# A change to a kernel

A Trainium2 kernel in raw Bass. Each change is traced through the code before it is run; then its result is given, and at the end why.

## The inputs

From the reference program:

~~~python
kernel_name = 'mk_xattn_ffn_d1_seqx_r8_0a059a'
~~~

The reference program's inputs, by name, type and shape:

~~~text
x: float32 [4, 256, 256]
ctx_1024: float32 [4, 256, 128]
L0_xattn_in_proj_w: float32 [256, 128]
L0_xattn_conv_w: float32 [256, 4]
L0_xattn_conv_b: float32 [256]
L0_xattn_x_proj_w: float32 [40, 256]
L0_xattn_dt_proj_w: float32 [256, 8]
L0_xattn_dt_proj_b: float32 [256]
L0_xattn_A_log: float32 [256, 16]
L0_xattn_D: float32 [256]
L0_ffn_Wg: float32 [256, 8]
L0_ffn_w1: float32 [8, 256, 1024]
L0_ffn_w2: float32 [8, 1024, 256]
~~~

## The kernel

This version passes the check below. Parts that the changes do not touch are left out, as marked.

~~~python
from contextlib import ExitStack
import numpy as np
import concourse.bass as bass
from concourse import mybir
F32 = mybir.dt.float32
F32R = mybir.dt.float32r
BF16 = mybir.dt.bfloat16
U32 = mybir.dt.uint32
ALU = mybir.AluOpType
ACT = mybir.ActivationFunctionType
AX = mybir.AxisListType
P = 128
B, L, DM = 4, 256, 256
DC = 128
DI, DS, TAPS, DR = 256, 16, 4, 8
EC = DI // P
T = B * L
TILES = T // P
BT = L // P
NE, TOPK, DFF = 8, 2, 1024
CAP = (5 * T * TOPK // NE + 3) // 4
SLOTS = NE * CAP
ET = (CAP + P - 1) // P
EROWS = [min(P, CAP - t * P) for t in range(ET)]
FC = DFF // P
KC = DM // P
ROW = DM + 2
# ... lines 28 to 34 stand in the diff
CEND = CBASE + BT * NE
NCONST = CEND + BT * NE
BC = 2 * DS
XPC = 2 * BC
WP = 4
FP = FC // WP
PAIRS = DS // 2
STEPS = B * PAIRS
DRING = 4
CASTS = 2
HRING = 3
SUMS = 2
SLOTS_DA = 2
# ... lines 48 to 54 stand in the diff
def c_bank(g):
    return WBANK if g == STEPS - 1 else CBANK
def cols(b):
    return slice(b * L, (b + 1) * L)
def tiles_of(b):
    return slice(b * BT, (b + 1) * BT)
def build(nc, x, ctx_t, inproj_t, xproj_t, dt_small, conv_w, chan, wg, w1, w2, consts, slot_numbers, sel,
          out):
    xe_dram = nc.dram_tensor("expert_rows", [SLOTS, ROW], F32, kind="Internal").ap()
    b_dram = nc.dram_tensor("b_rows", [B, DS, L], F32, kind="Internal").ap()
    with ExitStack() as ctx:
# ... lines 66 to 71 left out
        ch = sb("ch", [P, EC, NCH])
# ... lines 73 to 78 left out
        anegs = sb("anegs", [P, EC, DS])
# ... lines 80 to 104 left out
        slot = sb("slot", [P, TILES, TOPK])
        none0 = sb("none0", [P, BT])
        key = sb("key", [P, BT])
        sloti = sb("sloti", [P, TILES, TOPK], U32)
# ... lines 109 to 121 left out
        wdt = sm("wdt", [P, EC, DI])
        xnat = sm("xnat", [P, TILES, DM])
        zst = sm("zst", [P, TILES, DM])
        ctxs = sm("ctxs", [DC, T])
        xps = sm("xps", [P, EC, XPC])
# ... lines 127 to 129 left out
        sels = sm("sels", [XPC, BC], F32R)
        stack = sm("stack", [XPC, T], F32R)
        brow = sm("brow", [XPC, L])
        xnt = sm("xnt", [P, KC, BT * P])
        bsb = [sm(f"bsb{i}", [P, DS, L]) for i in range(2)]
        dbu = [sm(f"dbu{i}", [P, EC, 2, L]) for i in range(DRING)]
        h = [sm(f"h{i}", [P, EC, 2, L]) for i in range(HRING)]
        hc = [sm(f"hc{i}", [P, EC, 2, L]) for i in range(SUMS)]
        zs = w2raw
        conv0 = xnt
        spe, spl, spd, spt = [w1raw[:, i // 2, (i % 2) * EC * L:(i % 2 + 1) * EC * L].rearrange("p (c t) -> p c t", c=EC)
# ... lines 141 to 150 left out
        so_far = sb("so_far", [P, ET, DM])
        ps = ctx.enter_context(nc.psum_tensor("ps", [P, 8, 2 * L], F32))
        y = ps[:, YBANK, :].rearrange("p (t e) -> p t e", e=DI)
        def by_chunk(bank):
            return ps[:, bank, :].rearrange("p (c t) -> p c t", c=EC)
        def decays(r):
            return ps[:, DABANK + 2 * r:DABANK + 2 * r + 2, :]
        s = {n: ctx.enter_context(nc.semaphore(n)) for n in (
# ... lines 159 to 165 stand in the diff
            "oh_done pos_psum gates_done slots_done scattered0 scattered1 takes_done numbers_in meta_in "
            "w1hi_done w1lo_done w2hi_done w2lo_done xet_psum xthi_done xtlo_done meta_done "
            "h_psum hthi_done htlo_done o_psum o_done r_psum so_far_set so_far_in0 so_far_in1 so_far_in2 r_done res_out x1_out dve_step").split()}
        block = ctx.enter_context(nc.Block())
        @block.sync
        def _(sp):
            sp.dma_start(ctxs[:, cols(0)], ctx_t[:, cols(0)]).then_inc(s["ctx_in0"], 16)
            sp.dma_start(xps[:], xproj_t).then_inc(s["xps_in"], 16)
            sp.dma_start(xnat[:, tiles_of(0), :], x[:, tiles_of(0), :]).then_inc(s["x_in0"], 16)
            sp.dma_start(brow[0:XPC, 0:BC], sel).then_inc(s["sel_in"], 16)
            sp.dma_start(cst[:], consts).then_inc(s["small_in"], 16)
            sp.dma_start(wgs[:], wg).then_inc(s["small_in"], 16)
            sp.dma_start(ctxs[:, L:T], ctx_t[:, L:T]).then_inc(s["ctx_in"], 16)
            sp.dma_start(xnat[:, BT:TILES, :], x[:, BT:TILES, :]).then_inc(s["x_in"], 16)
            sp.dma_start(numbers[:], slot_numbers).then_inc(s["numbers_in"], 16)
            def spread_b(b):
                sp.wait_ge(s["brow_done"], b + 1)
                sp.dma_start(b_dram[b], brow[0:DS, :]).then_inc(s["brow_out"], 16)
# ... lines 184 to 186 left out
                for name, n0, n1 in (("b_lo_in", 0 if b else 2 * CASTS, PAIRS), ("b_hi_in", PAIRS, DS)):
                    sp.dma_start(bsb[b % 2][:, n0:n1, :], b_dram[b:b + 1, n0:n1, :].to_broadcast([P, n1 - n0, L])
                                 ).then_inc(s[name], 16)
            def x1_to_out(b):
                sp.wait_ge(s["x1_done"], b + 1)
                sp.dma_start(out[cols(b)].rearrange("(t p) d -> p t d", p=P), x1[:, tiles_of(b), :]
# ... lines 193 to 202 left out
            sp.wait_ge(s["delta_done"], EC * B)
# ... lines 204 to 238 left out
        def _(pool):
# ... lines 240 to 244 left out
            def z_rstd(n, tiles):
                pool.wait_ge(s["z_stats"], n)
                nc.gpsimd.tensor_scalar(vz[:, tiles], mvz[:, tiles, 1], EPS, None, ALU.add).then_inc(s["z_var"], 1)
                pool.wait_ge(s["z_var"], n)
                nc.gpsimd.tensor_tensor(rz[:, tiles], vz[:, tiles], nhalf[:, tiles], ALU.pow
                                        ).then_inc(s["z_rstd"], 1)
                pool.wait_ge(s["z_rstd"], n)
                nc.gpsimd.tensor_tensor(pmz[:, tiles], mvz[:, tiles, 0], rz[:, tiles], ALU.mult
                                        ).then_inc(s["z_mean"], 1)
                pool.wait_ge(s["z_mean"], n)
                nc.gpsimd.tensor_scalar(nmz[:, tiles], pmz[:, tiles], -1.0, None, ALU.mult
# ... lines 256 to 262 left out
            for c in range(EC):
                ins = nc.gpsimd.tensor_scalar(diagd[:, c, :], ident, ch[:, c, DSK:DSK + 1], None, ALU.mult)
            ins.then_inc(s["a_done"], 1)
            z_rstd(1, tiles_of(0))
# ... lines 267 to 270 left out
            def drive(j):
                b, p = divmod(j, PAIRS)
                pool.wait_ge(s["du_done"], b + 1)
# ... lines 274 to 279 left out
                nc.gpsimd.tensor_tensor(
                    dbu[j % DRING][:], du[:, :, None, cols(b)].to_broadcast([P, EC, 2, L]),
                    bsb[b % 2][:, None, 2 * p:2 * p + 2, :].to_broadcast([P, EC, 2, L]), ALU.mult
                ).then_inc(s["dbu_done"], 1)
            def softplus_d(b):
                pool.wait_ge(s["sp_exp"], b + 1)
                nc.gpsimd.tensor_scalar(spd, spe, 1.0, -1.0, ALU.add, ALU.add).then_inc(s["sp_d"], 1)
            def softplus_w(b):
                pool.wait_ge(s["sp_t"], b + 1)
                pool.wait_ge(s["sp_d"], b + 1)
                nc.gpsimd.tensor_tensor(spt, spt, spd, ALU.subtract).then_inc(s["sp_w"], 1)
            def softplus_delta(b):
                pool.wait_ge(s["sp_ln"], b + 1)
                pool.wait_ge(s["sp_w"], b + 1)
                nc.gpsimd.tensor_tensor(delta[:, :, cols(b)], spl, spt, ALU.add).then_inc(s["delta_done"], EC)
            def delta_u(b):
                pool.wait_ge(s["delta_done"], EC * (b + 1))
                nc.gpsimd.tensor_tensor(du[:, :, cols(b)], delta[:, :, cols(b)], u[:, :, cols(b)], ALU.mult
                                        ).then_inc(s["du_done"], 1)
            def add_x(b):
                pool.wait_ge(s["gate_done"], b + 1)
                nc.gpsimd.tensor_tensor(x1[:, tiles_of(b), :], x1[:, tiles_of(b), :], xnat[:, tiles_of(b), :], ALU.add
                                        ).then_inc(s["x1_done"], 1)
            def row_rstd(b):
                pool.wait_ge(s["ln_var"], b + 1)
                nc.gpsimd.tensor_scalar(vx[:, tiles_of(b)], mvx[:, tiles_of(b), 1], EPS, None, ALU.add
                                        ).then_inc(s["ln_eps"], 1)
                pool.wait_ge(s["ln_eps"], b + 1)
                nc.gpsimd.tensor_tensor(rx[:, tiles_of(b)], vx[:, tiles_of(b)], nhalf[:, tiles_of(b)], ALU.pow
                                        ).then_inc(s["ln_rstd"], 1)
            def send(b):
                pool.wait_ge(s["gates_done"], b + 1)
                pool.wait_ge(s["slots_done"], b + 1)
                for j in range(b * BT, (b + 1) * BT):
                    pool.wait_ge(s["xn_done"], j + 1)
                    for k in range(TOPK):
                        nc.gpsimd.indirect_dma_start(
                            xe_dram, bass.IndirectOffsetOnAxis(ap=sloti[:, j, k:k + 1], axis=0),
# ... lines 318 to 354 left out
            def fetch(e):
# ... lines 356 to 358 left out
                for t in range(ET):
                    nc.gpsimd.indirect_dma_start(
                        so_far[0:EROWS[t], t, :], None, out,
                        bass.IndirectOffsetOnAxis(ap=dst[0:EROWS[t], e * ET + t, :], axis=0),
                        bounds_check=T - 1, oob_is_err=False).then_inc(s[f"so_far_in{t}"], 16)
            def send_results(e):
                for t in range(ET):
                    pool.wait_ge(s["r_done"], ET * e + t + 1)
                    nc.gpsimd.indirect_dma_start(
                        out, bass.IndirectOffsetOnAxis(ap=dst[0:EROWS[t], e * ET + t, :], axis=0),
# ... lines 369 to 383 left out
        def _(act):
            act.dma_start(inps[:], inproj_t).then_inc(s["inp_in"], 16)
            act.dma_start(ch[:], chan).then_inc(s["ch_in"], 16)
# ... lines 387 to 389 left out
            def z_silu(tiles, scaled):
                act.wait_ge(s["z_scale"], scaled)
                for j in tiles:
                    ins = nc.scalar.activation(zs[:, j, :], xnat[:, j, :], ACT.Silu,
                                               bias=nmz[:, j:j + 1], scale=rz[:, j:j + 1])
                ins.then_inc(s["zs_done"], 1)
            def u_silu(b, bank):
                act.wait_ge(s["conv_psum"], b)
                for c in range(EC):
                    nc.scalar.activation(u[:, c, cols(b)], by_chunk(bank)[:, c, :], ACT.Silu,
                                         bias=ch[:, c, CB:CB + 1]).then_inc(s["u_done"], 1)
            def hi_rows(b):
                nc.scalar.activation(stack[:, cols(b)], ps[0:XPC, XBANK[b], 0:L], ACT.Copy).then_inc(s["hi_done"], 1)
            def b_rows(b):
                act.wait_ge(s["xp_psum"], b + 1)
                if b:
                    act.wait_ge(s["brow_out"], 16 * b)
                nc.scalar.activation(brow[0:DS, :], ps[0:DS, XBANK[b], 0:L], ACT.Copy).then_inc(s["brow_done"], 1)
            def decay_exps(b, bank):
# ... lines 409 to 416 stand in the diff
                nc.scalar.activation(spl, spe, ACT.Ln, bias=1.0).then_inc(s["sp_ln"], 1)
            def z_turned(b):
                act.wait_ge(s["zt_psum"], b + 1)
                nc.scalar.activation(zst[:, tiles_of(b), :], ps[:, WBANK, :].rearrange("p (j d) -> p j d", j=BT),
                                     ACT.Copy).then_inc(s["zt_done"], 1)
            def b_copy(j, bank):
                act.wait_ge(s["b_psum"], j + 1)
                nc.scalar.activation(bsb[0][:, 2 * j:2 * j + 2, :], by_chunk(bank), ACT.Copy
                                     ).then_inc(s["b_done"], 1)
            def decay(g):
                b, p = divmod(g, PAIRS)
                for c in range(EC):
# ... lines 429 to 432 left out
                    act.wait_ge(s["delta_done"], EC * b + c + 1)
                    for i in range(2):
                        n = 2 * p + i
                        ins = nc.scalar.activation(
                            decays(g % SLOTS_DA)[:, c, i * L + 1:(i + 1) * L],
                            delta[:, c, b * L + 1:(b + 1) * L],
                            ACT.Exp, scale=anegs[:, c, n:n + 1])
                    ins.then_inc(s["da_done"], 1)
            def x1_turned(b):
# ... lines 442 to 444 left out
                nc.scalar.activation(xnt[:], by_chunk(BBANK), ACT.Copy).then_inc(s["xt_done"], 1)
            def normalise(j):
                act.wait_ge(s["ln_scale"], j // BT + 1)
                nc.scalar.activation(xrow[:, j, :, 0:DM],
                                     x1[:, j:j + 1, :].to_broadcast([P, TOPK, DM]), ACT.Identity,
                                     bias=nmx[:, j:j + 1], scale=rx[:, j:j + 1]).then_inc(s["xn_done"], 1)
            def row_scales(b):
                act.wait_ge(s["ln_rstd"], b + 1)
                nc.scalar.activation(nrx[:, tiles_of(b)], rx[:, tiles_of(b)], ACT.Copy, scale=-1.0
                                     ).then_inc(s["ln_neg"], 1)
                act.wait_ge(s["ln_neg"], b + 1)
                for j in range(b * BT, (b + 1) * BT):
                    ins = nc.scalar.activation(nmx[:, j:j + 1], mvx[:, j, 0:1], ACT.Copy, scale=nrx[:, j:j + 1])
                ins.then_inc(s["ln_scale"], 1)
            def top_exp(b):
                act.wait_ge(s["oh_done"], b + 1)
                for j in range(b * BT, (b + 1) * BT):
                    ins = nc.scalar.activation(ntop[:, j:j + 1], top[:, j, 0:1], ACT.Copy, scale=nrx[:, j:j + 1])
                ins.then_inc(s["top_bias"], 1)
                act.wait_ge(s["top_bias"], b + 1)
                for j in range(b * BT, (b + 1) * BT):
                    ins = nc.scalar.activation(etop[:, j, :], top[:, j, :], ACT.Exp, bias=ntop[:, j:j + 1],
                                               scale=rx[:, j:j + 1])
                ins.then_inc(s["top_exp"], 1)
            def split_w1(e, m):
# ... lines 470 to 472 left out
                nc.scalar.activation(w1hi[:, :, fs], w1raw[:, :, fs], ACT.Copy
                                     ).then_inc(s["w1hi_done"], 1)
            act.wait_ge(s["wdt_psum"], 1)
            nc.scalar.activation(wdt[:], ps[:, YBANK, :].rearrange("p (k d) -> p k d", k=EC), ACT.Copy
                                 ).then_inc(s["wdt_done"], 1)
            act.wait_ge(s["ch_in"], 16)
            for c in range(EC):
                act.wait_ge(s["cv_done"], c + 1)
                nc.scalar.activation(u[:, c, cols(0)], conv0[:, c, :], ACT.Silu, bias=ch[:, c, CB:CB + 1]
# ... lines 482 to 491 stand in the diff
            hi_rows(0)
            b_copy(1, WBANK)
            act.wait_ge(s["a_neg"], 1)
            decay(0)
            decay(1)
            def silu_pieces(b, bank, tiles, scaled):
                nc.scalar.preload_act_table(ACT.Silu)
                u_silu(b, bank)
                z_silu(tiles, scaled)
                nc.scalar.preload_act_table_set(EXP_SET)
            for g in range(STEPS):
# ... lines 503 to 511 left out
                    silu_pieces(3, WBANK, range(3 * BT, TILES), 2)
                if nb < B:
                    if p == (1 if b else 2):
                        b_rows(nb)
                        hi_rows(nb)
                        decay_exps(nb, WBANK)
                        logs(nb)
                if b >= 1:
                    if p == (2 if b == B - 1 else 4):
# ... lines 521 to 533 stand in the diff
            for j in range((B - 1) * BT, TILES):
                normalise(j)
            top_exp(B - 1)
            def split_w2(e, m):
                fs = slice(m * FP, (m + 1) * FP)
                act.wait_ge(s["w2_in"], 16 * (e + 1))
                act.wait_ge(s["o_psum"], e)
                nc.scalar.activation(w2hi[:, fs, :], w2raw[:, fs, :], ACT.Copy).then_inc(s["w2hi_done"], 1)
            def rows_hi(e):
                act.wait_ge(s["xet_psum"], e + KC)
                nc.scalar.activation(xthi[:, :, bass.ds(e * CAP, CAP)], ps[:, 6:8, 0:CAP], ACT.Copy
# ... lines 545 to 548 left out
            def expert(e, first, last):
# ... lines 550 to 553 left out
                if not last:
# ... lines 555 to 557 left out
                if last:
                    for c in range(KC):
                        act.wait_ge(s["o_psum"], NE + c)
                        nc.scalar.activation(eot[:, c, :], ps[:, 4 + c, 0:CAP], ACT.Copy
                                             ).then_inc(s["o_done"], 1)
                else:
                    act.wait_ge(s["o_psum"], e + 1)
                    nc.scalar.activation(eot[:], ps[:, 4:6, 0:CAP], ACT.Copy).then_inc(s["o_done"], 1)
            for c in range(KC):
                act.wait_ge(s["xet_psum"], c + 1)
                nc.scalar.activation(xthi[:, c, 0:CAP], ps[:, 6 + c, 0:CAP], ACT.Copy
# ... lines 569 to 574 left out
        def _(pe):
            pe.wait_ge(s["ones_made"], 1)
            def keep_clock(n, bank):
                for _ in range(n):
                    nc.tensor.matmul(ps[:, bank, 0:P], onesf[:], onesf[:], start=True, stop=True)
            def x_proj(b, c, bank):
                return nc.tensor.matmul(ps[0:XPC, bank, 0:L], xps[:, c, :], u[:, c, cols(b)],
                                        start=(c == 0), stop=(c == EC - 1))
            def dt_bias(bank):
                for c in range(EC):
                    nc.tensor.matmul(by_chunk(bank)[:, c, :], dts[0:1, 2 * DI + c * P:2 * DI + (c + 1) * P],
                                     onesf[0:1, 0:1].to_broadcast([1, L]), start=(c == 0), stop=False,
                                     skip_group_check=True)
            def dt_part(b, k, bank):
                for c in range(EC):
# ... lines 590 to 595 stand in the diff
                for k in range(TAPS):
                    ins = nc.tensor.matmul(acc[:, k:L], cwb[:, TAPS - 1 - k, c * P:(c + 1) * P],
                                           ctxs[:, b * L:(b + 1) * L - k], start=(c == 0 and k == 0),
                                           stop=(k == TAPS - 1), skip_group_check=True)
                if c == EC - 1:
                    ins.then_inc(s["conv_psum"], 1)
            def z_turn(b):
                for n in range(2 * BT):
# ... lines 604 to 608 left out
            def b_cast(j, bank):
                for i in range(2):
                    n = 2 * j + i
                    for c in range(EC):
                        ins = nc.tensor.matmul(ps[:, bank, i * L:(i + 1) * L], xps[:, c, n:n + 1].to_broadcast([P, P]),
                                               u[:, c, cols(0)], start=(i == 0 and c == 0), stop=(c == EC - 1),
                                               skip_group_check=True)
                ins.then_inc(s["b_psum"], 1)
            def c_cast(g):
                b, p = divmod(g, PAIRS)
                pe.wait_ge(s["stack_done"], b + 1)
                if g == STEPS - 1:
                    pe.wait_ge(s["zt_done"], B)
                elif g:
                    pe.wait_ge(s["mult_done"], g)
                for i in range(2):
                    n = DS + 2 * p + i
                    ins = nc.tensor.matmul(ps[:, c_bank(g), i * L:(i + 1) * L], sels[:, n:n + 1].to_broadcast([XPC, P]),
                                           stack[:, cols(b)], start=(i == 0), stop=True, skip_group_check=True)
                ins.then_inc(s["c_psum"], 1)
            def open_sums(b):
                for t in range(BT):
                    for c in range(EC):
                        nc.tensor.matmul(y[:, t, c * P:(c + 1) * P],
                                         u[:, c, b * L + t * P:b * L + (t + 1) * P], diagd[:, c, :],
                                         start=(t == 0 and c == 0), stop=False, skip_group_check=True)
            def add_state(g, tiles):
                pe.wait_ge(s["mult_done"], g + 1)
                for t in tiles:
# ... lines 638 to 644 left out
            def turn(rows, first, last):
                for c in range(KC):
                    for t in range(BT):
                        ins = nc.tensor.matmul(
                            ps[:, BBANK, (2 * c + t) * P:(2 * c + t + 1) * P],
                            rows[:, t, c * P:(c + 1) * P], ident, start=(first and c == 0 and t == 0), stop=last,
                            is_transpose=True, skip_group_check=True)
                return ins
            def turn_x1(b):
                pe.wait_ge(s["x1_done"], b + 1)
                turn(x1[:, tiles_of(b), :], True, True).then_inc(s["xt_psum"], 1)
            def logits(b):
                pe.wait_ge(s["wg_done"], 1)
                pe.wait_ge(s["xt_done"], b + 1)
                for t in range(BT):
                    for c in range(KC):
                        ins = nc.tensor.matmul(ps[:, BBANK, t * NE:(t + 1) * NE],
# ... lines 662 to 665 left out
            def counts(b):
                pe.wait_ge(s["oh_done"], b + 1)
                before = ps[:, BBANK, 0:BT * NE].rearrange("p (t e) -> p t e", e=NE)
                nc.tensor.matmul(before, onesf[0:1, :], cst[0:1, CBASE:CBASE + BT * NE].rearrange("p (t e) -> p t e", e=NE),
                                 start=True, stop=False, skip_group_check=True)
                for k in range(TOPK):
                    last = nc.tensor.matmul(before, tri[:], oh[:, tiles_of(b), k, :], start=False, stop=False,
                                            skip_group_check=True)
                    for t in range(1, BT):
                        last = nc.tensor.matmul(before[:, t:BT, :], ones[:], oh[:, b * BT:(b + 1) * BT - t, k, :],
                                                start=False, stop=False, skip_group_check=True)
                    for j in range(b * BT):
                        last = nc.tensor.matmul(before, ones[:], oh[:, j:j + 1, k, :].to_broadcast([P, BT, NE]),
                                                start=False, stop=False, skip_group_check=True)
                last.then_inc(s["pos_psum"], 1)
            keep_clock(6, V0BANK)
            pe.wait_ge(s["inp_in"], 16)
            pe.wait_ge(s["ctx_in0"], 16)
# ... lines 684 to 699 stand in the diff
                    ins = x_proj(b, c, bank)
                ins.then_inc(s["xp_psum"], 1)
            pe.wait_ge(s["xps_in"], 16)
            b_cast(0, BBANK)
            project(0, XBANK[0])
            b_cast(1, WBANK)
            pe.wait_ge(s["ctx_in"], 16)
            pe.wait_ge(s["cw_done"], 1)
            conv(1, 0, YBANK)
            pe.wait_ge(s["sel_done"], 1)
            pe.wait_ge(s["brow_done"], 1)
            c_cast(0)
            conv(1, 1, YBANK)
            pe.wait_ge(s["small_in"], 32)
            pe.wait_ge(s["b_done"], 1)
            for c in range(KC):
                ins = nc.tensor.matmul(ps[:, BBANK, 0:NE], onesf[:], wgs[:, c, :], start=(c == 0),
                                       stop=(c == KC - 1))
            ins.then_inc(s["wg_psum"], 1)
            for g in range(STEPS):
# ... lines 720 to 734 stand in the diff
                        pe.wait_ge(s["u_done"], 2 * EC)
                    else:
                        pe.wait_ge(s["gate_done"], b)
                    open_sums(b)
                add_state(g, range(BT)).then_inc(s["ysum_done"], 1)
                if nb < B and p == (0 if b else 1):
                    pe.wait_ge(s["u_done"], EC * (nb + 1))
                    if b == 0:
                        pe.wait_ge(s["wg_done"], 1)
                        pe.wait_ge(s["b_done"], CASTS)
                    else:
                        pe.wait_ge(s["zt_done"], b)
                    if b >= 2:
                        pe.wait_ge(s["slots_done"], b - 1)
                    project(nb, XBANK[nb])
                    dt_bias(WBANK)
                    dt_part(nb, 0, WBANK)
                    dt_part(nb, 1, WBANK).then_inc(s["v_psum"], 1)
# ... lines 753 to 759 stand in the diff
                    elif nb < B:
                        pe.wait_ge(s["sp_t"], nb + 1)
# ... lines 762 to 767 stand in the diff
                        pe.wait_ge(s["brow_done"], nb + 1)
                    else:
                        pe.wait_ge(s["slots_done"], b - 1)
                    turn_x1(b - 1)
            def place_rows(c):
                for t in range(ET):
                    nc.tensor.matmul(ps[:, 6 + c, t * P:t * P + EROWS[t]],
                                     xe[0:EROWS[t], t, c * P:(c + 1) * P],
                                     cst[0:EROWS[t], CID:CID + EROWS[t]], start=(t == 0), stop=False,
                                     skip_group_check=True)
            pe.wait_ge(s["scan_done"], SLOTS_DA + STEPS)
            keep_clock(4, DABANK)
            pe.wait_ge(s["gate_done"], B)
            turn(zst[:, tiles_of(B - 1), :], False, True).then_inc(s["xt_psum"], 1)
            keep_clock(3, DABANK)
# ... lines 783 to 793 stand in the diff
                return nc.tensor.matmul(out_, lo_a, hi_b, start=False, stop=stop)
            def turn_rows(e):
                pe.wait_ge(s["xe_in"], 32 * (e + 1))
                for c in range(KC):
                    for t in range(ET):
                        ins = nc.tensor.transpose(ps[:, 6 + c, t * P:t * P + EROWS[t]],
                                                  xe[0:EROWS[t], t, c * P:(c + 1) * P],
                                                  cst[0:EROWS[t], CID:CID + EROWS[t]])
# ... lines 802 to 809 left out
            def expert(e, first, last):
# ... lines 811 to 815 left out
                if first:
# ... lines 817 to 828 left out
                for f in range(4 if first else 0, FC):
# ... lines 830 to 837 left out
                    if f == 1 and not first:
                        pe.wait_ge(s["o_done"], e)
                        turn_results(e - 1).then_inc(s["r_psum"], 1)
                if not last and not first:
# ... lines 842 to 847 left out
                for c in range(KC if last else 1):
                    for f in range(FC):
                        if first and f == 4:
# ... lines 851 to 855 left out
                        if last:
                            ins = out_part(f, c)
                        else:
                            for cc in range(KC):
                                ins = out_part(f, cc)
                    ins.then_inc(s["o_psum"], 1)
            for c in range(KC):
                for t in range(BT):
                    pe.wait_ge(s["takes_done"], t + 1)
                    pe.wait_ge(s["xn_done"], (B - 1) * BT + t + 1)
                    ins = nc.tensor.matmul(ps[:, 6 + c, 0:CAP], xrow[:, (B - 1) * BT + t, 0, c * P:(c + 1) * P],
# ... lines 867 to 872 stand in the diff
            expert(NE - 1, False, True)
            pe.wait_ge(s["r_done"], ET * (NE - 1))
            for c in range(KC):
                pe.wait_ge(s["o_done"], NE + c)
                ins = turn_results(NE - 1, [c])
            ins.then_inc(s["r_psum"], 1)
        @block.vector
        def _(dve):
# ... lines 881 to 885 left out
            def open_slot(r):
                nc.vector.memset(decays(r).rearrange("p b (n t) -> p b n t", t=L)[:, :, :, 0:1], 0.0
                                 ).then_inc(s["scan_done"], 1)
            def z_stats(tiles):
                for j in tiles:
                    ins = nc.vector.bn_stats(stats[:, j, :], xnat[:, j, :])
                return ins
            def z_variance(tiles, ins):
                link(ins)
                for j in tiles:
                    ins = nc.vector.bn_aggr(mvz[:, j, :], stats[:, j, :])
                ins.then_inc(s["z_stats"], 1)
            def lo_rows(b):
                dve.wait_ge(s["hi_done"], b + 1)
                dve.wait_ge(s["brow_done"], b + 1)
                nc.vector.tensor_tensor(stack[BC:2 * BC, cols(b)], ps[BC:2 * BC, XBANK[b], 0:L],
                                        stack[BC:2 * BC, cols(b)].bitcast(F32), ALU.subtract
                                        ).then_inc(s["stack_done"], 1)
            def softplus_t(b, bank):
                dve.wait_ge(s["sp_exp"], b + 1)
                if b:
                    dve.wait_ge(s["delta_done"], EC * b)
                nc.vector.scalar_tensor_tensor(out=spt, in0=by_chunk(bank), scalar=0.0, in1=spe,
                                               op0=ALU.max, op1=ALU.add).then_inc(s["sp_t"], 1)
# ... lines 910 to 912 left out
            for k, c, steps in ((0, 0, 0), (0, 1, 0), (1, 0, 1), (2, 0, 3), (1, 1, 2), (3, 0, 4), (2, 1, 5), (3, 1, 6)):
                bank = (WBANK, CBANK)[c]
                tap = ch[:, c, CONVW + TAPS - 1 - k:CONVW + TAPS - k]
                if k == 0:
                    ins = nc.vector.tensor_scalar(conv0[:, c, :], ps[:, bank, 0:L], tap, None, ALU.mult)
                else:
                    dve.wait_ge(s["cv_step"], steps)
                    ins = nc.vector.scalar_tensor_tensor(
                        out=conv0[:, c, k:L], in0=ps[:, bank, 0:L - k], scalar=tap, in1=conv0[:, c, k:L],
                        op0=ALU.mult, op1=ALU.add)
                ins.then_inc(s["cv_done" if k == TAPS - 1 else "cv_step"], 1)
            dve.wait_ge(s["x_in0"], 16)
# ... lines 925 to 933 stand in the diff
            dve.wait_ge(s["sp_w"], 1)
            dve.wait_ge(s["sp_ln"], 1)
# ... lines 936 to 941 stand in the diff
                                    ).then_inc(s["du_done"], 1)
            dve.wait_ge(s["du_done"], 1)
            dve.wait_ge(s["b_done"], 1)
            nc.vector.tensor_tensor(
                dbu[0][:], du[:, :, None, cols(0)].to_broadcast([P, EC, 2, L]),
                bsb[0][:, None, 0:2, :].to_broadcast([P, EC, 2, L]), ALU.mult).then_inc(s["first_dbu"], 1)
            def scan(g):
                if g:
# ... lines 950 to 954 left out
                for c in range(EC):
                    dve.wait_ge(s["da_done"], EC * g + c + 1)
                    nc.vector.tensor_tensor_scan(h[g % HRING][:, c].rearrange("p n t -> p (n t)"),
                                                 decays(g % SLOTS_DA)[:, c, :],
                                                 dbu[g % DRING][:, c].rearrange("p n t -> p (n t)"), 0.0,
                                                 ALU.mult, ALU.add).then_inc(s["scan_done" if c else "half_done"], 1)
            def mult(g):
# ... lines 962 to 965 left out
                nc.vector.tensor_tensor(hc[g % SUMS][:].rearrange("p c n t -> p c (n t)"),
                                        h[g % HRING][:].rearrange("p c n t -> p c (n t)"),
                                        ps[:, c_bank(g):c_bank(g) + 1, :].to_broadcast([P, EC, 2 * L]),
                                        ALU.mult).then_inc(s["mult_done"], 1)
            def gate_y(b):
                dve.wait_ge(s["zt_done"], b + 1)
                dve.wait_ge(s["ysum_done"], PAIRS * (b + 1))
                rows = (zst if b == B - 1 else x1)[:, tiles_of(b), :]
                nc.vector.tensor_tensor(rows, y[:], zst[:, tiles_of(b), :], ALU.mult).then_inc(s["gate_done"], 1)
# ... lines 975 to 984 left out
            def choose(b):
                tiles = tiles_of(b)
                js = range(b * BT, (b + 1) * BT)
                dve.wait_ge(s["lg_psum"], b + 1)
                def lg(j):
                    return ps[:, BBANK, (j % BT) * NE:(j % BT + 1) * NE]
# ... lines 991 to 993 left out
                topi = ps[:, BBANK, TOPAT:TOPAT + BT * NE].bitcast(U32).rearrange("p (t e) -> p t e", e=NE)
# ... lines 995 to 997 left out
                nc.vector.tensor_tensor(
                    oh[:, tiles, :, :],
# ... lines 1000 to 1002 left out
            def find_key(b):
                dve.wait_ge(s["oh_done"], b + 1)
                link(nc.vector.tensor_tensor(none0[:], oh[:, tiles_of(b), 0, 0], oh[:, tiles_of(b), 1, 0], ALU.add))
                link(nc.vector.tensor_scalar(none0[:], none0[:], -FAR, FAR, ALU.mult, ALU.add))
                dve.wait_ge(s["pos_psum"], b + 1)
                at = ps[:, BBANK, 0:BT * NE].rearrange("p (t e) -> p t e", e=NE)
                link(nc.vector.tensor_tensor(key[:], at[:, :, 0], none0[:], ALU.add))
# ... lines 1010 to 1013 left out
            def place(b):
                tiles = tiles_of(b)
                dve.wait_ge(s["pos_psum"], b + 1)
                at = ps[:, BBANK, 0:BT * NE].rearrange("p (t e) -> p t e", e=NE)
                link(nc.vector.tensor_tensor(over[:], at, cst[:, CEND:CEND + BT * NE].rearrange("p (t e) -> p t e", e=NE),
                                             ALU.is_ge))
                link(nc.vector.scalar_tensor_tensor(out=place_of[:], in0=over[:], scalar=DROPPED, in1=at,
                                                    op0=ALU.mult, op1=ALU.add))
# ... lines 1022 to 1029 stand in the diff
                nc.vector.tensor_tensor(xrow[:, tiles, :, DM], etop[:, tiles, 0:TOPK],
                                        rsum[:, tiles, None].to_broadcast([P, BT, TOPK]), ALU.mult
                                        ).then_inc(s["gates_done"], 1)
            def low_w1(e, m):
                fs = slice(m * FP * P, (m + 1) * FP * P)
                dve.wait_ge(s["w1hi_done"], WP * e + m + 1)
                nc.vector.tensor_tensor(w1lo[:, :, fs], w1raw[:, :, fs], w1hi[:, :, fs].bitcast(F32),
                                        ALU.subtract).then_inc(s["w1lo_done"], 1)
            scan(0)
            lo_rows(0)
            for g in range(STEPS):
                b, p = divmod(g, PAIRS)
                if g + 1 < STEPS:
                    scan(g + 1)
# ... lines 1044 to 1050 stand in the diff
                if b == 0:
                    if p == 0:
                        dve.wait_ge(s["wg_psum"], 1)
                        nc.vector.scalar_tensor_tensor(
                            out=wgs[:], in0=ps[:, BBANK:BBANK + 1, 0:NE].to_broadcast([P, KC, NE]), scalar=-1.0 / DM,
                            in1=wgs[:], op0=ALU.mult, op1=ALU.add).then_inc(s["wg_done"], 1)
                    if p == 1:
                        dve.wait_ge(s["x_in"], 16)
                    if p in (1, 2, 3):
                        ins = z_stats(range(2 * p, 2 * p + 2))
                    if p == 3:
                        z_variance(range(BT, TILES), ins)
                if b >= 1:
                    if p == 0:
# ... lines 1065 to 1074 stand in the diff
            nc.vector.tensor_tensor(x1[:, tiles_of(last), :], zst[:, tiles_of(last), :], xnat[:, tiles_of(last), :],
                                    ALU.add).then_inc(s["x1_done"], 1)
            variance(last, row_stats(last))
# ... lines 1078 to 1083 stand in the diff
                else:
                    dve.wait_ge(s["xe_in"], 32 * (e + 1))
                for t0, t1, rows in ((0, 2, P), (2, 3, EROWS[2])):
                    tiles = bass.ds(e * ET + t0, t1 - t0)
                    two = meta0[0:rows, t0:t1, :] if first else xe[0:rows, t0:t1, DM:ROW]
                    nc.vector.tensor_copy(gates[0:rows, tiles, :], two[:, :, 0:1])
                    nc.vector.tensor_copy(dst[0:rows, tiles, :], two[:, :, 1:2]
                                          ).then_inc(s["meta_done"], 1)
            def rows_lo(e):
# ... lines 1093 to 1101 left out
            def gated_rows(e):
                dve.wait_ge(s["r_psum"], e + 1)
                for t in range(ET):
                    dve.wait_ge(s[f"so_far_in{t}"], 16 * (e + 1))
                    rows = slice(0, EROWS[t])
                    nc.vector.scalar_tensor_tensor(
                        out=eo[rows, t, :], in0=ps[rows, 6 + t // 2, (t % 2) * DM:(t % 2 + 1) * DM],
                        scalar=gates[rows, bass.ds(e * ET + t, 1), 0], in1=so_far[rows, t, :],
                        op0=ALU.mult, op1=ALU.add).then_inc(s["r_done"], 1)
            def expert(e, first, last):
                for f in range(FC):
                    hidden_lo(e, f)
                    if f == 3 and not first:
                        gated_rows(e - 1)
                    if last and f in (5, 6):
# ... lines 1117 to 1122 left out
                if first:
                    metas(0, True)
                if not last:
# ... lines 1126 to 1137 left out
            gated_rows(NE - 1)
def kernel(x, ctx_1024, L0_xattn_in_proj_w, L0_xattn_conv_w, L0_xattn_conv_b, L0_xattn_x_proj_w,
           L0_xattn_dt_proj_w, L0_xattn_dt_proj_b, L0_xattn_A_log, L0_xattn_D, L0_ffn_Wg, L0_ffn_w1,
           L0_ffn_w2):
    from concourse import bacc
    from concourse.bass_utils import run_bass_kernel_spmd
    def by_chunk(a):
        a = np.asarray(a)
# ... lines 1146 to 1152 stand in the diff
    dt_small[0, 2 * DI:] = np.asarray(L0_xattn_dt_proj_b)
    consts = np.zeros((P, NCONST), np.float32)
    consts[:, CID:CID + P] = np.eye(P)
    consts[:, CTRI:CTRI + P] = np.triu(np.ones((P, P)), 1)
    for j in range(TILES):
        consts[:, CDST + j] = j * P + np.arange(P)
    consts[:, CIOTA:CIOTA + NE] = np.arange(NE)
    consts[:, CBASE:CEND] = np.tile(CAP * np.arange(NE), BT)
    consts[:, CEND:NCONST] = np.tile(CAP * np.arange(1, NE + 1), BT)
    arrays = {
        "x": by_chunk(np.asarray(x).reshape(T, DM)),
        "ctx_t": np.asarray(ctx_1024).reshape(T, DC).T,
        "inproj_t": np.asarray(L0_xattn_in_proj_w).T,
        "xproj_t": by_chunk(np.concatenate([x_proj[:, DR:]] * 2, axis=1)),
        "dt_small": dt_small,
        "conv_w": np.asarray(L0_xattn_conv_w).reshape(DI, TAPS).T,
        "chan": by_chunk(chan),
        "wg": by_chunk(L0_ffn_Wg),
# ... lines 1171 to 1174 left out
        "sel": np.tile(np.eye(BC, dtype=np.float32), (2, 1)),
    }
    nc = bacc.Bacc("TRN2", target_bir_lowering=False, num_devices=1)
    ins, feed = {}, {}
# ... lines 1179 to 1181 left out
        ins[name] = nc.dram_tensor("in_" + name, a.shape, mybir.dt.from_np(a.dtype), kind="ExternalInput").ap()
# ... lines 1183 to 1185 left out
    return r.results[0]["out"].reshape(B, L, DM)
~~~

## The check

Each version is built for the chip and then run in the instruction-level simulator with its race detector on. The run must end, and the outputs must be finite and agree with the reference within bounds. A version can fail by a data race, a semaphore race, a deadlock, NaN or inf, wrong values, a read of memory that it has not written, or a refusal by the build. The simulator fills memory that was never written with NaN and refuses most reads of bytes that still belong to an earlier tile.

## Change 1, to the kernel above

~~~diff
--- before.py
+++ after.py
@@ -28,7 +28,8 @@
 DROPPED = 8192.0
 EPS = 1e-5
 CB, DSK, CONVW, ALOG = 0, 1, 2, 2 + TAPS
-NCH = ALOG + DS
+DTB = ALOG + DS
+NCH = DTB + 1
 CID, CTRI, CDST = 0, P, 2 * P
 CIOTA = CDST + TILES
 CBASE = CIOTA + NE
@@ -48,7 +49,7 @@
 W1_LATER = 4
 EXP_SET = "natural_log_exp_and_others"
 YBANK, CBANK, BBANK, WBANK, DABANK = 0, 1, 2, 3, 4
-V0BANK = DABANK + 3
+V0BANK = DABANK + 2
 XBANK = [CBANK] + [BBANK] * (B - 1)
 TOPAT = 2 * BT * NE
 FAR = 8192.0
@@ -159,7 +160,7 @@
             "ones_made ctx_in0 ctx_in inp_in dts_in xps_in x_in0 x_in small_in sel_in sel_done w1_in w2_in xe_in fill_made xe_filled "
             "cw_in ch_in cw_done a_done const_done xe0_psum wdt_psum wdt_done cv_step cv_done conv_psum u_done "
             "xp_psum hi_done brow_done brow_out b_lo_in b_hi_in stack_done v_psum "
-            "sp_abs sp_exp sp_ln sp_d sp_t sp_w delta_done du_done a_exp a_neg "
+            "sp_abs sp_relu sp_exp sp_ln sp_d sp_t sp_w delta_done du_done a_exp a_neg "
             "z_stats z_var z_rstd z_mean z_scale zs_done zt_psum zt_done wg_psum wg_done "
             "b_psum b_done c_psum da_done half_done scan_done dbu_done first_dbu mult_done ysum_done "
             "gate_done x1_done ln_var ln_eps ln_rstd ln_neg ln_scale xn_done xt_psum xt_done lg_psum top_bias top_exp "
@@ -409,8 +410,12 @@
                 act.wait_ge(s["v_psum"], b + 1)
                 if b:
                     act.wait_ge(s["delta_done"], EC * b)
-                nc.scalar.activation(spe, by_chunk(bank), ACT.Abs).then_inc(s["sp_abs"], 1)
-                act.wait_ge(s["sp_abs"], b + 1)
+                    nc.scalar.activation(spe, by_chunk(bank), ACT.Abs).then_inc(s["sp_abs"], 1)
+                else:
+                    for c in range(EC):
+                        nc.scalar.activation(spe[:, c, :], ps[:, bank + c, 0:L], ACT.Abs,
+                                             bias=ch[:, c, DTB:DTB + 1]).then_inc(s["sp_abs"], 1)
+                act.wait_ge(s["sp_abs"], EC + b)
                 nc.scalar.activation(spe, spe, ACT.Exp, scale=-1.0).then_inc(s["sp_exp"], 1)
             def logs(b):
                 act.wait_ge(s["sp_exp"], b + 1)
@@ -482,10 +487,10 @@
                                      ).then_inc(s["u_done"], 1)
             nc.scalar.preload_act_table_set(EXP_SET)
             nc.scalar.activation(anegs[:], ch[:, :, ALOG:ALOG + DS], ACT.Exp).then_inc(s["a_exp"], 1)
+            act.wait_ge(s["sel_in"], 16)
+            nc.scalar.activation(sels[:], brow[0:XPC, 0:BC], ACT.Copy).then_inc(s["sel_done"], 1)
             decay_exps(0, V0BANK)
             logs(0)
-            act.wait_ge(s["sel_in"], 16)
-            nc.scalar.activation(sels[:], brow[0:XPC, 0:BC], ACT.Copy).then_inc(s["sel_done"], 1)
             b_copy(0, BBANK)
             act.wait_ge(s["sel_done"], 1)
             b_rows(0)
@@ -521,13 +526,14 @@
                         x1_turned(b - 1)
                     if p == (3 if b == B - 1 else 5):
                         row_scales(b - 1)
-                        top_exp(b - 1)
                         for j in range((b - 1) * BT, b * BT):
                             normalise(j)
+                    if p == (4 if b == B - 1 else 6):
+                        top_exp(b - 1)
                 if b == B - 1 and p == 5:
                     for m in range(WP):
                         split_w1(0, m)
-                if p == (7 if b < B - 2 else 6):
+                if p == (7, 7, 6, 2)[b]:
                     z_turned(b)
             x1_turned(B - 1)
             row_scales(B - 1)
@@ -590,6 +596,11 @@
                     ins = nc.tensor.matmul(by_chunk(bank)[:, c, :], wdt[:, k, c * P:(c + 1) * P],
                                            u[:, k, cols(b)], start=False, stop=(k == EC - 1),
                                            skip_group_check=True)
+                return ins
+            def first_dt(k):
+                for c in range(EC):
+                    ins = nc.tensor.matmul(ps[:, V0BANK + c, 0:L], wdt[:, k, c * P:(c + 1) * P], u[:, k, cols(0)],
+                                           start=(k == 0), stop=(k == EC - 1))
                 return ins
             def conv(b, c, bank):
                 acc = by_chunk(bank)[:, c, :]
@@ -684,16 +695,17 @@
             for c, bank in ((0, WBANK), (1, CBANK)):
                 nc.tensor.matmul(ps[:, bank, 0:L], inps[:, c * P:(c + 1) * P], ctxs[:, cols(0)],
                                  start=True, stop=True).then_inc(s["xe0_psum"], 1)
+            keep_clock(2, BBANK)
             pe.wait_ge(s["dts_in"], 16)
             for k in range(EC):
                 ins = nc.tensor.matmul(ps[:, YBANK, k * DI:(k + 1) * DI], dts[:, DI + k * P:DI + (k + 1) * P],
                                        dts[:, 0:DI], start=(k == 0), stop=True, skip_group_check=True)
             ins.then_inc(s["wdt_psum"], 1)
-            dt_bias(V0BANK)
+            keep_clock(6, BBANK)
             pe.wait_ge(s["wdt_done"], 1)
             for k in range(EC):
                 pe.wait_ge(s["u_done"], k + 1)
-                ins = dt_part(0, k, V0BANK)
+                ins = first_dt(k)
             ins.then_inc(s["v_psum"], 1)
             def project(b, bank):
                 for c in range(EC):
@@ -720,15 +732,12 @@
                 b, p = divmod(g, PAIRS)
                 nb = b + 1
                 if b >= 1:
-                    if p == (2 if b == B - 1 else 4):
+                    if p == (3 if b == B - 1 else 5):
                         logits(b - 1)
-                    if p == (3 if b == B - 1 else 5):
+                    if p == (4 if b == B - 1 else 6):
                         counts(b - 1)
                 if g + 1 < STEPS:
                     c_cast(g + 1)
-                else:
-                    pe.wait_ge(s["slots_done"], B - 1)
-                    turn(xnat[:, tiles_of(B - 1), :], True, False)
                 if p == 0:
                     if b == 0:
                         pe.wait_ge(s["a_done"], 1)
@@ -753,7 +762,7 @@
                 if b + 2 < B and p in (3, 4):
                     pe.wait_ge(s["sp_t"], nb + 1)
                     conv(b + 2, p - 3, WBANK)
-                if p == (6 if b + 2 < B else 5):
+                if p == (6, 6, 5, 1)[b]:
                     pe.wait_ge(s["zs_done"], (1, 2, 2, 3)[b])
                     if b + 2 < B:
                         pe.wait_ge(s["u_done"], EC * (b + 3))
@@ -762,6 +771,9 @@
                     else:
                         pe.wait_ge(s["zt_done"], b)
                     z_turn(b)
+                if b == B - 1 and p == 5:
+                    pe.wait_ge(s["slots_done"], B - 1)
+                    turn(xnat[:, tiles_of(B - 1), :], True, False)
                 if b >= 1 and p == (1 if b == B - 1 else 3):
                     if nb < B:
                         pe.wait_ge(s["stack_done"], nb + 1)
@@ -783,11 +795,8 @@
             logits(B - 1)
             pe.wait_ge(s["xe_in"], 32)
             place_rows(0)
-            keep_clock(4, DABANK)
             counts(B - 1)
             place_rows(1)
-            pe.wait_ge(s["slots_done"], B)
-            pe.wait_ge(s["zt_done"], B)
             def split_mm(out_, hi_a, lo_a, hi_b, lo_b, start, stop):
                 nc.tensor.matmul(out_, hi_a, hi_b, start=start, stop=False)
                 nc.tensor.matmul(out_, hi_a, lo_b, start=False, stop=False)
@@ -867,6 +876,7 @@
                                            takes[:, t, :], start=False, stop=(t == BT - 1),
                                            skip_group_check=True)
                 ins.then_inc(s["xet_psum"], 1)
+            pe.wait_ge(s["slots_done"], B)
             expert(0, True, False)
             with pe.Fori(1, NE - 1) as e:
                 expert(e, False, False)
@@ -925,9 +935,14 @@
             z_variance(range(BT), z_stats(range(BT)))
             dve.wait_ge(s["a_exp"], 1)
             nc.vector.tensor_scalar(anegs[:], anegs[:], -1.0, None, ALU.mult).then_inc(s["a_neg"], 1)
+            for c in range(EC):
+                dve.wait_ge(s["sp_abs"], c + 1)
+                nc.vector.tensor_scalar(spt[:, c, :], ps[:, V0BANK + c, 0:L], ch[:, c, DTB:DTB + 1], 0.0,
+                                        ALU.add, ALU.max).then_inc(s["sp_relu"], 1)
             dve.wait_ge(s["sp_exp"], 1)
             nc.vector.tensor_scalar(spd, spe, 1.0, -1.0, ALU.add, ALU.add).then_inc(s["sp_d"], 1)
-            softplus_t(0, V0BANK)
+            dve.wait_ge(s["sp_relu"], EC)
+            nc.vector.tensor_tensor(spt, spt, spe, ALU.add).then_inc(s["sp_t"], 1)
             dve.wait_ge(s["sp_d"], 1)
             dve.wait_ge(s["sp_t"], 1)
             nc.vector.tensor_tensor(spt, spt, spd, ALU.subtract).then_inc(s["sp_w"], 1)
@@ -936,6 +951,7 @@
             for c in range(EC):
                 nc.vector.tensor_tensor(delta[:, c, cols(0)], spl[:, c, :], spt[:, c, :], ALU.add
                                         ).then_inc(s["delta_done"], 1)
+            dve.wait_ge(s["sp_relu"], EC)
             open_slot(1)
             dve.wait_ge(s["delta_done"], EC)
             nc.vector.tensor_tensor(du[:, :, cols(0)], delta[:, :, cols(0)], u[:, :, cols(0)], ALU.mult
@@ -1022,8 +1038,10 @@
                 link(nc.vector.tensor_tensor(ohc[:, tiles, :, :], oh[:, tiles, :, :],
                                              place_of[:, :, None, :].to_broadcast([P, BT, TOPK, NE]), ALU.mult))
                 link(nc.vector.tensor_reduce(slot[:, tiles, :], ohc[:, tiles, :, :], AX.X, ALU.add))
+                nc.vector.tensor_copy(sloti[:, tiles, :], slot[:, tiles, :]).then_inc(s["slots_done"], 1)
+            def weigh(b):
+                tiles = tiles_of(b)
                 dve.wait_ge(s["top_exp"], b + 1)
-                nc.vector.tensor_copy(sloti[:, tiles, :], slot[:, tiles, :]).then_inc(s["slots_done"], 1)
                 link(nc.vector.tensor_reduce(rsum[:, tiles], etop[:, tiles, :], AX.X, ALU.add))
                 link(nc.vector.reciprocal(rsum[:, tiles], rsum[:, tiles]))
                 dve.wait_ge(s["const_done"], 1)
@@ -1044,7 +1062,7 @@
                 mult(g)
                 nb = b + 1
                 if nb < B:
-                    if p == (1 if b else 2):
+                    if p == 2:
                         lo_rows(nb)
                     if p == (2 if b else 3):
                         softplus_t(nb, WBANK)
@@ -1065,10 +1083,12 @@
                         gate_y(b - 1)
                     if p == (1 if b == B - 1 else 2):
                         variance(b - 1, row_stats(b - 1))
-                    if p == (2 if b == B - 1 else 4):
+                    if p == (3 if b == B - 1 else 5):
                         choose(b - 1)
                     if p == (4 if b == B - 1 else 6):
                         place(b - 1)
+                    if p == (5 if b == B - 1 else 7):
+                        weigh(b - 1)
             last = B - 1
             gate_y(last)
             dve.wait_ge(s["gate_done"], B)
@@ -1078,6 +1098,7 @@
             choose(last)
             find_key(last)
             place(last)
+            weigh(last)
             def metas(e, first):
                 if first:
                     dve.wait_ge(s["meta_in"], 32)
@@ -1146,7 +1167,7 @@
         return a.reshape(a.shape[0] // P, P, -1).transpose(1, 0, 2)
     x_proj = np.asarray(L0_xattn_x_proj_w).T
     chan = np.concatenate([np.asarray(a).reshape(DI, -1) for a in (
-        L0_xattn_conv_b, L0_xattn_D, L0_xattn_conv_w, L0_xattn_A_log)], axis=1)
+        L0_xattn_conv_b, L0_xattn_D, L0_xattn_conv_w, L0_xattn_A_log, L0_xattn_dt_proj_b)], axis=1)
     dt_small = np.zeros((DR, 3 * DI), np.float32)
     dt_small[:, 0:DI] = np.asarray(L0_xattn_dt_proj_w).T
     dt_small[:, DI:2 * DI] = np.asarray(L0_xattn_x_proj_w)[0:DR]
~~~

### Trace

1. Hunks in order.
- `DTB` is a new column of `ch`; `NCH` grows by 1.
- `V0BANK` goes from 7 to 6; with `+ c` it covers banks 6 and 7, both banks of `decays(1)`.
- New semaphore `sp_relu`.
- `decay_exps`: batch 0 takes two biased `Abs` from `ps[:, bank + c, 0:L]`; the `sp_abs` wait becomes `EC + b`.
- The `sels` copy moves ahead of `decay_exps(0, V0BANK)`.
- ScalarE: `top_exp(b - 1)` one step later; `z_turned(3)` moves from p=6 to p=2.
- TensorE: new `first_dt`; `keep_clock` on BBANK twice; `dt_bias(V0BANK)` gone.
- TensorE: `logits`, `counts` one step later; `turn(xnat...)` moves from p=7 to p=5; `z_turn(3)` from p=5 to p=1.
- TensorE tail: one `keep_clock` and two waits go; `slots_done >= B` returns before `expert(0)`.
- VectorE: relu from banks 6, 7 replaces `softplus_t(0)`; extra `sp_relu` wait before `open_slot(1)`.
- `place` splits off `weigh`; `lo_rows` always at p=2; `choose` one step later; `weigh(last)` added.
- Host: `dt_proj_b` appended to `chan`.

2. `ch[:, c, DTB]`. ALOG = 6, DTB = 22, NCH = 23. Host columns 1+1+4+16+1 = 23, with the bias last. ScalarE reads it after `act.wait_ge(s["ch_in"], 16)`. VectorE reads it after `sp_abs`, which ScalarE raises after that wait. An fp32 [P,1] pointer scalar with one PSUM tensor input is legal on VectorE.

3. Banks 6 and 7 at the start. `keep_clock(6, V0BANK)` now writes bank 6, columns 0:128; `first_dt(0)` has `start=True` for c=0 (bank 6) and c=1 (bank 7), separate banks, so neither clears the other's bits. The Trainium skill, "PSUM — Partial Sum Buffer", states that matmuls start and complete in program order, so `v_psum` on the last one covers all four. Values: Abs(v+bias) and max(v+bias, 0), plus `spe`, equal the old chain.

4. Do ScalarE and VectorE meet in one bank? VectorE's read of bank 6+c follows `sp_abs >= c + 1`, raised by the `Abs` on that same bank. While VectorE reads bank 6, ScalarE reads bank 7. `sp_abs` counts: batch 0 gives 2, wait 2; batch 1 gives 3, wait 3; batch 3 gives 5, wait 5. Batch 1's increment follows `delta_done >= 2`, after both VectorE waits.

5. `spt`, `spe`, `open_slot(1)`. `spt += spe` follows `sp_exp >= 1` and `sp_relu >= 2`; `sp_t` still gets 1. The memset on banks 6, 7 follows `sp_relu >= 2`, which implies both `Abs` are complete. `decay(1)` waits `delta_done`, raised after `sp_w`, `sp_t`, `sp_relu`; its slot wait is in lines left out.

6. `keep_clock` on BBANK precedes `b_cast(0, BBANK)` with `start=True`; the first outside read, `b_copy(0)`, waits `b_psum >= 1`. `onesf` is covered by `ones_made`. The moved `sels` copy keeps `sel_in`, and `b_rows(0)` still follows `sel_done >= 1` before writing `brow`.

7. BBANK in batch b=1 (and 2). TensorE: `project(2)` at p=0; `turn_x1(0)` at p=3 after `stack_done >= 3`, `brow_done >= 3`; VectorE's `lo_rows(2)` at p=2 follows `mult(10)` and waits `hi_done >= 3` from ScalarE p=1. `c_cast(11)` at p=2 waits `mult_done >= 11`, given before `lo_rows`; no cycle. `logits(0)` at p=5 waits `xt_done` from ScalarE p=4. `counts(0)` at the head of p=6 waits `oh_done`; `choose(0)` at VectorE p=5 follows `scan(14)`, `mult(13)`, whose `c_cast(13)` came at p=4. `place(0)` at p=6 follows `mult(14)` (`c_cast(14)` at p=5) and waits `pos_psum`. `project(3)` at b=2 waits `slots_done >= 1`, now raised in `place` after linked reads of `at`.

8. `slots_done` no longer implies `top_exp`. `top_exp` reads `top`, `nrx`, `rx`, none in BBANK. `weigh` waits `top_exp >= b + 1`: b=1 has `top_exp(0)` at ScalarE p=6, `weigh(0)` at p=7; b=3 has p=4 and p=5. `send` waits both `gates_done` and `slots_done`. ScalarE's `top_exp` at p=6 waits `oh_done` from VectorE p=5, which needs only decays issued earlier; the loop's `decay` placement is left out.

9. WBANK in batch 3. `z_turn(3)` at g=25 waits `zs_done >= 3` and `zt_done >= 3`. `z_turned(2)` is at b=2, p=6, g=22. `softplus_t(3)` read WBANK before `z_turn(2)` (`sp_t >= 4`). Is `zs_done >= 3` raised early enough? Three increments, one from each call of `silu_pieces`. The call `silu_pieces(3, WBANK, range(3 * BT, TILES), 2)` holds `u_silu(3)`, which TensorE awaits at b=1, p=6 (`u_done >= 8`); `z_silu` follows it directly, so the count is reached in batch 1. `z_turned(3)` at ScalarE p=2 follows `x1_turned(2)`; it writes `zst` tiles 6:8, first read by `gate_y(3)` after `zt_done >= 4`. `c_cast(31)` at g=30 writes WBANK after `zt_done >= B`.

10. `zs` is `w2raw`; the later load that overwrites it lies in lines left out. The removed tail wait `zt_done >= B` is already met in `c_cast(31)`.

11. BBANK in batch 3. g=25: `turn_x1(2)` after `slots_done >= 2` (`place(1)` at g=22). g=27: `logits(2)`; VectorE `choose(2)` after `mult(27)`, whose `c_cast(27)` came at g=26. g=28: `counts(2)`, `place(2)`. g=29: `c_cast(30)`, `add_state(29)`, then `slots_done >= 3` and `turn(xnat...)`. `x1_turned(2)` finished before `logits(2)` through `xt_done >= 3`; `choose(2)` before `counts(2)` through `oh_done`. Nothing printed touches BBANK until `turn(zst..., False, True)`, and the bit-clearing starts in between go to other banks.

12. Tail. `place_rows(1)` and the `takes` matmuls on banks 6, 7 now run without `slots_done >= 4`. Banks 6, 7 were freed by `scan_done >= SLOTS_DA + STEPS`. They read `xe` (`xe_in >= 32`), `takes` (`takes_done`), `xrow[..., 0, 0:DM]` (`xn_done`). `weigh(last)` writes column `DM` only, disjoint from 0:256. `place(last)` reads BBANK, and the first expert matmul follows the restored `slots_done >= B`. `mult(31)`'s WBANK read precedes `gate_done >= B`. Who else relied on `slots_done` for the gates in `metas(0, True)` lies in lines left out; `meta_in >= 32` is its printed wait, and `weigh(last)` precedes it.

13. Weighing. The printed lines show no cycle, no unordered bank pair and no changed value. The riskiest new access is VectorE's read of `ps[:, V0BANK + c, 0:L]` beside ScalarE's, closed by `dve.wait_ge(s["sp_abs"], c + 1)`; next is the earlier `turn(xnat...)`, closed by `slots_done >= B - 1`. The residual risk is a race through omitted lines. A pass is expected.

Verdict before the run: it passes the check (chance of passing: 70 in 100).

### Result

The version passed the check. It also gave the right result on a Trainium2 chip.

## Why change 1 passed

A near version failed with a data race:

~~~text
PsumBankConflict: PSUM bank conflict (core 0): DVE READ(ps) and the earlier Activation READ(ps) both use PSUM bank 7, partitions 0-31, and nothing orders them: the earlier instruction is Activation instruction #11 and engine DVE is only synchronized with Activation instructions through #8.
Prior Instruction I-741 : ACT Activation out=[dt.float32@w1raw_set+256:[[2048, 128], [1, 256]]] in=[dt.float32@ps_set+3840:[[4096, 128], [1, 256]], dt.float32@ch_set+45:[[46, 128], [1, 1]], 1, 0] func=ActivationFunctionType.Abs  update:S[sp_abs]++1
[cut]
~~~

From that version to this one (the hunks that bear on the fault; one other is left out):

~~~diff
--- before.py
+++ after.py
@@ -50,5 +50,5 @@
 EXP_SET = "natural_log_exp_and_others"
 YBANK, CBANK, BBANK, WBANK, DABANK = 0, 1, 2, 3, 4
-V0BANK = DABANK + 3
+V0BANK = DABANK + 2
 XBANK = [CBANK] + [BBANK] * (B - 1)
 TOPAT = 2 * BT * NE
@@ -411,11 +411,10 @@
                 if b:
                     act.wait_ge(s["delta_done"], EC * b)
-                    ins = nc.scalar.activation(spe, by_chunk(bank), ACT.Abs)
+                    nc.scalar.activation(spe, by_chunk(bank), ACT.Abs).then_inc(s["sp_abs"], 1)
                 else:
                     for c in range(EC):
-                        ins = nc.scalar.activation(spe[:, c, :], by_chunk(bank)[:, c, :], ACT.Abs,
-                                                   bias=ch[:, c, DTB:DTB + 1])
-                ins.then_inc(s["sp_abs"], 1)
-                act.wait_ge(s["sp_abs"], b + 1)
+                        nc.scalar.activation(spe[:, c, :], ps[:, bank + c, 0:L], ACT.Abs,
+                                             bias=ch[:, c, DTB:DTB + 1]).then_inc(s["sp_abs"], 1)
+                act.wait_ge(s["sp_abs"], EC + b)
                 nc.scalar.activation(spe, spe, ACT.Exp, scale=-1.0).then_inc(s["sp_exp"], 1)
             def logs(b):
@@ -593,9 +592,14 @@
                                      onesf[0:1, 0:1].to_broadcast([1, L]), start=(c == 0), stop=False,
                                      skip_group_check=True)
-            def dt_part(b, k, bank, first=False):
+            def dt_part(b, k, bank):
                 for c in range(EC):
                     ins = nc.tensor.matmul(by_chunk(bank)[:, c, :], wdt[:, k, c * P:(c + 1) * P],
-                                           u[:, k, cols(b)], start=(first and c == 0), stop=(k == EC - 1),
+                                           u[:, k, cols(b)], start=False, stop=(k == EC - 1),
                                            skip_group_check=True)
+                return ins
+            def first_dt(k):
+                for c in range(EC):
+                    ins = nc.tensor.matmul(ps[:, V0BANK + c, 0:L], wdt[:, k, c * P:(c + 1) * P], u[:, k, cols(0)],
+                                           start=(k == 0), stop=(k == EC - 1))
                 return ins
             def conv(b, c, bank):
@@ -702,5 +706,5 @@
             for k in range(EC):
                 pe.wait_ge(s["u_done"], k + 1)
-                ins = dt_part(0, k, V0BANK, k == 0)
+                ins = first_dt(k)
             ins.then_inc(s["v_psum"], 1)
             def project(b, bank):
@@ -932,7 +936,7 @@
             dve.wait_ge(s["a_exp"], 1)
             nc.vector.tensor_scalar(anegs[:], anegs[:], -1.0, None, ALU.mult).then_inc(s["a_neg"], 1)
-            dve.wait_ge(s["v_psum"], 1)
             for c in range(EC):
-                nc.vector.tensor_scalar(spt[:, c, :], by_chunk(V0BANK)[:, c, :], ch[:, c, DTB:DTB + 1], 0.0,
+                dve.wait_ge(s["sp_abs"], c + 1)
+                nc.vector.tensor_scalar(spt[:, c, :], ps[:, V0BANK + c, 0:L], ch[:, c, DTB:DTB + 1], 0.0,
                                         ALU.add, ALU.max).then_inc(s["sp_relu"], 1)
             dve.wait_ge(s["sp_exp"], 1)
~~~

The weakest place is the new VectorE read of batch 0's pre-softplus sums in PSUM, beside ScalarE's `Abs` reads. The deciding rule comes from the Trainium skill, "PSUM — Partial Sum Buffer": two engines on one bank and quadrant at once collide, even two readers on disjoint columns. The message agrees.

The near version kept both chunks in bank 7 (`DABANK + 3`), and VectorE's last wait before the relu was `v_psum`, which orders it after TensorE, not after ScalarE's `Abs` reads; its earlier `a_exp` wait covers only earlier ScalarE work. I-741 is the `Abs` of c=1: `ps` offset 3840 = 7·512 + 256, `ch` offset 45 = 23 + 22. The VectorE instruction is cut from the message; it is likely the relu `tensor_scalar` on `by_chunk(V0BANK)`.

The original kernel was protected because `softplus_t(0, V0BANK)` waits `sp_exp`, which follows `sp_abs`.

This version closes the race with two things. `first_dt` puts chunk c in bank `V0BANK + c` (6 and 7), each opened by `start=(k == 0)`. Each `Abs` raises `sp_abs`, and `dve.wait_ge(s["sp_abs"], c + 1)` holds VectorE off bank 6+c until ScalarE has left it. With the per-chunk wait but one shared bank, relu c=0 could still meet `Abs` c=1 (not run). `act.wait_ge(s["sp_abs"], EC + b)` matches the counts 2, 3, 4, 5.

The trace in hindsight. Step 4 decided it: VectorE's read of bank 6+c follows the `Abs` on that bank, the ordering whose absence failed the near version. Step 13 named the same line.

Step 12 is false in part: "`place_rows(1)` ... now run without `slots_done >= 4`". The removed wait stood after `place_rows(1)`, so only the `takes` matmuls lost it.

Steps resting on left-out lines include 5 (slot wait of `decay(1)`), 8 (`decay` placement; `top` lying outside BBANK), 9 (three `zs_done` increments), 12 (`metas(0, True)`). The pass shows no detected race or deadlock there; the chip run gave the right result.

To carry over. When a change lets VectorE read a PSUM result that ScalarE also reads, check that a semaphore from the other reader orders the two per bank; a wait on the producing matmul alone does not. Per-chunk overlap of the two readers needs each chunk in its own bank or quadrant.
